# A change to a kernel

A Trainium2 kernel in raw Bass. Each change is traced through the code before it is run; then its result is given, and at the end why.

## The inputs

The reference program's inputs, by name, type and shape:

~~~text
x: float32 [50000, 256]
src: int32 [25000]
dst: int32 [25000]
edge_attr_3: float32 [25000, 3]
L0_gnn_W: float32 [8, 256, 256]
L0_gnn_att_src: float32 [8, 256]
L0_gnn_att_dst: float32 [8, 256]
L0_gnn_bias_gat: float32 [8, 256]
L0_gnn_gate_weights: float32 [8]
L0_gnn_ln_gamma: float32 [256]
L0_gnn_ln_beta: float32 [256]
L0_gnn_Wo: float32 [256, 256]
L0_gnn_bo: float32 [256]
L1_gnn_W1: float32 [3, 128]
L1_gnn_b1: float32 [128]
L1_gnn_W2: float32 [128, 1]
L1_gnn_b2: float32 [1]
L1_gnn_Wc: float32 [256, 256]
L1_gnn_bc: float32 [256]
~~~

## The kernel

This version passes the check below. Parts that the changes do not touch are left out, as marked.

~~~python
from contextlib import ExitStack
import numpy as np
import concourse.bass as bass
from concourse import mybir
FP32 = mybir.dt.float32
FP32R = mybir.dt.float32r
BF16 = mybir.dt.bfloat16
I32 = mybir.dt.int32
ALU = mybir.AluOpType
ACT = mybir.ActivationFunctionType
AX = mybir.AxisListType
P = 128
N = 50000
E = 25000
D = 256
A = D // P
H = 8
TB = 4
BLK = TB * P
EB = -(-E // BLK)
EP = EB * BLK
ET = EP // P
NB = 2 * -(-N // (2 * BLK))
NT = NB * TB
K = 14
C = EP // K
CT = C // P
SP_ROWS = H * K
RP = SP_ROWS + K
ROW = D + 4
# ... lines 31 to 34 left out
LAST_BASE = N - BLK
def pipeline(eng, units, unroll, depth, steps):
    most = max(lag for lag, _ in steps)
    head = unroll * (-(-(most + depth) // unroll))
    whole = units // unroll * unroll
    def peeled(turn):
        for lag, fn in steps:
            g = turn - lag
            if 0 <= g < units:
                fn(g, g % unroll, g // unroll)
    for turn in range(head):
        peeled(turn)
    with eng.Fori(head // unroll, whole // unroll) as j:
        for r in range(unroll):
            for lag, fn in steps:
                fn(j * unroll + (r - lag), (r - lag) % unroll, j + (r - lag) // unroll)
    for turn in range(whole, units + most):
        peeled(turn)
def wait_reuse(eng, sem, count):
    if not isinstance(count, int) or count > 0:
        eng.wait_ge(sem, count)
def hold(eng, sem, count, gate):
    if not isinstance(count, int):
        eng.wait_ge(sem, count)
        eng.sem_inc(gate, 1)
    elif count > 0:
        eng.wait_ge(sem, count)
def build(nc, x, edge_index_cols, edge_dst_cols, edge_next_cols, dst_runs, edge_attr_t,
          W, att_src, att_dst, bias_gat, gate_weights, gamma_cols, beta_cols, Wo, bo,
          W1, b1, W2, b2, Wc, bc, out, dbg=None):
    diff_t = nc.dram_tensor("diff_t", (EB, P, A * BLK), FP32).ap()
    scores = nc.dram_tensor("scores", (2 * H, EP), FP32).ap()
    edge_pre = nc.dram_tensor("edge_pre", (1, EP), FP32).ap()
    same_row = nc.dram_tensor("same_row", (K, C), BF16).ap()
    last_of = nc.dram_tensor("last_of", (N, 1), I32).ap()
    gat_tab = nc.dram_tensor("gat_tab", (EP, ROW), FP32).ap()
    x1_tab = nc.dram_tensor("x1_tab", (N, ROW), FP32).ap()
    gcn_tab = nc.dram_tensor("gcn_tab", (EP, ROW), FP32).ap()
    ctx = ExitStack()
    with ctx:
        def sb(name, shape, dt=FP32, stack=ctx):
            return stack.enter_context(nc.sbuf_tensor(name, shape, dt))
        used = []
        def sem(name):
            used.append(nc.alloc_semaphore(name))
            return used[-1]
        bank = [ctx.enter_context(nc.psum_tensor(f"bank{i}", [P, 512], FP32)) for i in range(8)]
        sp_gate = sem("sp_gate")
        pool_gate = sem("pool_gate")
        dve_gate = sem("dve_gate")
# ... lines 85 to 91 stand in the diff
        out_bias = sb("out_bias", [P, D])
        bc_parts = sb("bc_parts", [3, D], BF16)
# ... lines 94 to 126 left out
        SL = 4
# ... lines 128 to 142 left out
        with ExitStack() as ph:
# ... lines 144 to 176 left out
            with nc.Block() as block:
                @block.gpsimd
                def _(pool):
# ... lines 180 to 187 left out
                    def gather(b, s, q):
# ... lines 189 to 193 left out
                        for t in range(TB):
                            for rows, c in ((xs, t), (xd, TB + t)):
                                nc.gpsimd.indirect_dma_start(
                                    out=rows[:, s, t, :], out_offset=None, in_=x[:, :],
                                    in_offset=bass.IndirectOffsetOnAxis(ap=idx[:, s, c:c + 1], axis=0),
                                    bounds_check=N - 1, oob_is_err=False).then_inc(a_rows[s], 16)
# ... lines 200 to 202 left out
                def _(sp):
                    sp.dma_start(idx_cols[:, :, :], edge_index_cols.rearrange("p (b c) -> p b c", b=EB)).then_inc(s_idx, 16)
                    for to, of in v_loads:
                        sp.dma_start(to, of).then_inc(s_vload, 16)
                    for r in range(H + 1):
                        sp.dma_start(dseg[r * K:(r + 1) * K, :], dst_runs).then_inc(s_segload, 16)
                    def load_attr(b, s, q):
                        hold(sp, a_zps, b + 1 - SL, sp_gate)
                        sp.dma_start(attr[:, s, :], edge_attr_t[:, bass.ds(b * BLK, BLK)]).then_inc(a_attr[s], 16)
# ... lines 212 to 215 left out
                    def store_scores(b, s, q):
                        hold(sp, a_ssb, b + 1, sp_gate)
                        sp.dma_start(scores[:, bass.ds(b * BLK, BLK)], sc[:, s % 2, :]).then_inc(a_sout[s % 2], 16)
                        sp.dma_start(edge_pre[:, bass.ds(b * BLK, BLK)], pre[:, s % 2, :]).then_inc(a_sout[s % 2], 16)
# ... lines 220 to 224 left out
                def _(dve):
                    done = [0]
                    def link(ins):
                        done[0] += 1
                        ins.then_inc(s_prep, 1)
                        dve.wait_ge(s_prep, done[0])
                    def prepare():
# ... lines 232 to 244 left out
                        nc.vector.tensor_scalar(gsh[0:SP_ROWS, H:H + 1], gate_rows[0:SP_ROWS, :], gmax[0:SP_ROWS, 0:1], None,
                                                ALU.subtract).then_inc(s_gexp_in, 1)
# ... lines 247 to 266 left out
                    def evacuate(b, s, q):
# ... lines 268 to 271 left out
                        nc.vector.tensor_scalar(sc[:, s2, :], bank[5][0:2 * H, :], SLOPE, None, ALU.mult).then_inc(a_lrelu, 1)
# ... lines 273 to 315 left out
                def _(act):
                    for to, of in mlp_loads:
                        act.dma_start(to, of).then_inc(s_mlpload, 16)
# ... lines 319 to 321 left out
                    def evacuate(b, s, q):
# ... lines 323 to 326 left out
                        nc.scalar.activation(d_t[:, s, 1, :], bank[1][:, :], ACT.Copy).then_inc(a_dsb, 1)
                        act.wait_ge(a_xps, b + 1)
                        nc.scalar.activation(x_t[:, s, 0, :], bank[2][:, :], ACT.Copy)
                        nc.scalar.activation(x_t[:, s, 1, :], bank[3][:, :], ACT.Copy).then_inc(a_xsb, 1)
# ... lines 331 to 370 left out
        with s_ph as ph:
# ... lines 372 to 391 left out
            bet = sb("bet", [P, A], stack=ph)
            bet_bc = sb("bet_bc", [P, A, P], stack=ph)
# ... lines 394 to 399 stand in the diff
            none_yet = sb("none_yet", [80, N // 80], I32, stack=ph)
            dst_c = sb("dst_c", [P, ET], I32, stack=ph)
# ... lines 402 to 407 left out
            w_loads = [
                (bias_bc[:, :], bias_gat.rearrange("h d -> (h d)").partition_broadcast(P)),
# ... lines 410 to 412 left out
                (bo_row[:, :], bo.partition_broadcast(P)),
# ... lines 414 to 416 left out
            with nc.Block() as block:
                @block.sync
                def _(sp):
# ... lines 420 to 423 left out
                    for to, of in w_loads:
                        sp.dma_start(to, of).then_inc(s_wts, 16)
                    hold(sp, s_noedge, 1, sp_gate)
                    sp.dma_start(last_of.rearrange("(p c) o -> p (c o)", p=80), none_yet[:, :]).then_inc(s_nostore, 16)
                    hold(sp, s_same_in, 1, sp_gate)
                    sp.dma_start(same_row, same_bf[:, :]).then_inc(s_same_out, 16)
# ... lines 430 to 442 left out
                def _(pool):
                    done = [0]
                    def link(ins):
                        done[0] += 1
                        ins.then_inc(s_pool, 1)
                        pool.wait_ge(s_pool, done[0])
# ... lines 449 to 453 left out
                    for h in range(H):
# ... lines 455 to 457 left out
                        if h == 0:
                            link(nc.gpsimd.tensor_scalar(m1[:, :, :], wh, g, None, ALU.mult))
                            link(nc.gpsimd.tensor_scalar(bgat[:, :], bh, g, None, ALU.mult))
                        else:
                            link(nc.gpsimd.tensor_scalar(head_w[:, :, :], wh, g, None, ALU.mult))
                            link(nc.gpsimd.tensor_tensor(m1[:, :, :], m1[:, :, :], head_w[:, :, :], ALU.add))
                            link(nc.gpsimd.tensor_scalar(head_b[:, :], bh, g, None, ALU.mult))
                            link(nc.gpsimd.tensor_tensor(bgat[:, :], bgat[:, :], head_b[:, :], ALU.add))
# ... lines 466 to 471 stand in the diff
                        link(nc.gpsimd.tensor_scalar(bet_bc[:, a, :], ones[:, :], bet[:, a:a + 1], None, ALU.mult))
                    pool.sem_inc(s_wg, 1)
                    link(nc.gpsimd.tensor_copy(bc_16[:, 0, :], bc_one[:, :]))
                    link(nc.gpsimd.tensor_tensor(bc_rest[:, :], bc_one[:, :], bc_16[:, 0, :], ALU.subtract))
                    link(nc.gpsimd.tensor_copy(bc_16[:, 1, :], bc_rest[:, :]))
                    link(nc.gpsimd.tensor_tensor(bc_rest[:, :], bc_rest[:, :], bc_16[:, 1, :], ALU.subtract))
                    nc.gpsimd.tensor_copy(bc_16[:, 2, :], bc_rest[:, :]).then_inc(s_bc, 1)
                    pool.wait_ge(s_mean_sb, 1)
                    for a in range(A):
                        link(nc.gpsimd.tensor_tensor(cwo[:, a, :], wg[:, a, :], means[:, 0, :], ALU.subtract))
                    link(nc.gpsimd.tensor_tensor(out_bias[:, :], bo_row[:, :], means[:, 1, :], ALU.add))
                    pool.wait_ge(s_hi, 1)
                    link(nc.gpsimd.tensor_tensor(w_lo[:, :, :], w_sb[:, :, :], w_hi[:, :, :].bitcast(FP32), ALU.subtract))
                @block.scalar
                def _(act):
                    act.wait_ge(s_pen, 1)
                    nc.scalar.activation(pen_p[0:RP, :], same_p[0:RP, :], ACT.Identity, scale=HUGE, bias=huge_col[0:RP, 0:1]).then_inc(s_pen, 1)
                    nc.scalar.activation(pen_n[0:RP, :], same_n[0:RP, :], ACT.Identity, scale=HUGE, bias=huge_col[0:RP, 0:1]).then_inc(s_pen, 1)
                    nc.scalar.activation(same_bf[:, :], same_p[0:K, :], ACT.Copy).then_inc(s_same_in, 1)
                    act.wait_ge(s_pre_load, 16)
                    nc.scalar.activation(wpre[:, :], wpre[:, :], ACT.Exp, scale=-1.0).then_inc(s_wexp, 1)
                    nc.scalar.activation(w_hi[:, :, :], w_sb[:, :, :], ACT.Copy).then_inc(s_hi, 1)
# ... lines 494 to 508 left out
                def _(dve):
                    done = [0]
                    scans = [0]
                    def link(ins):
                        done[0] += 1
                        ins.then_inc(s_dve, 1)
                        dve.wait_ge(s_dve, done[0])
# ... lines 516 to 549 left out
                    nc.vector.tensor_tensor(run1[0:RP, :], s_edge[0:RP, :], run2[0:RP, :], ALU.subtract).then_inc(s_exp_in, 1)
                    nc.vector.tensor_tensor(work[0:RP, :], s_self[0:RP, :], run2[0:RP, :], ALU.subtract).then_inc(s_exp_in, 1)
# ... lines 552 to 559 left out
                    nc.vector.scalar_tensor_tensor(run1[0:RP, :], s_edge[0:RP, :], gate_rows[0:RP, 0:1], run2[0:RP, :],
                                                   ALU.mult, ALU.mult).then_inc(s_beta, 1)
                    for n, (j, m) in enumerate(GRP):
                        dve.wait_ge(s_cols, n + 1)
                        src = bank[2 + n % 2][:, :].rearrange("p (j r) -> p j r", r=P)
                        to = beta_cols_sb[:, :, :].rearrange("p h (k j) -> p j (h k)", j=CT)
                        nc.vector.tensor_copy(to[:, j:j + m, :], src[:, 0:m, 0:RP])
                        src = bank[4 + n % 2][:, :].rearrange("p (j r) -> p j r", r=P)
                        to = deg_inv[:, :].rearrange("p (k j) -> p j k", j=CT)
# ... lines 569 to 604 left out
                                                       ident[0:RP, 0:RP])
                        last.then_inc(s_cols, 1)
# ... lines 607 to 613 stand in the diff
        b_lo = sem("b_lo")
        b_u = sem("b_u")
# ... lines 616 to 623 left out
        b_pad = sem("b_pad")
        b_out = [sem(f"b_out{s}") for s in range(2)]
        b_idx = sem("b_idx")
# ... lines 627 to 632 stand in the diff
            acc = sb("acc", [P, 2, 2, D], stack=ph)
            gsum = sb("gsum_b", [P, 2, TB, D], stack=ph)
            pfx = sb("pfx", [P, 2, A, BLK], stack=ph)
            grow = sb("grow", [P, 2, TB, ROW], stack=ph)
            note = sb("note", [P, 2, 2 * TB], I32, stack=ph)
            with nc.Block() as block:
                @block.sync
                def _(sp):
                    def load(b, s, q):
                        hold(sp, b_lo, b - 1, sp_gate)
                        sp.dma_start(dt[:, s, :, :].rearrange("p a e -> p (a e)"),
                                     diff_t[bass.ds(b, 1), :, :].rearrange("o p c -> (o p) c")).then_inc(b_load[s], 16)
                        if isinstance(b, int) and b == 1:
                            sp.dma_start(mask[:, :], same_row.rearrange("k c -> (k c)").partition_broadcast(P)).then_inc(s_mask, 16)
                    def store(b, s, q):
                        hold(sp, b_rowsum, b + 1, sp_gate)
                        sp.dma_start(gat_tab[bass.ds(b * BLK, BLK), :].rearrange("(t p) c -> p t c", p=P),
                                     grow[:, s, :, :]).then_inc(b_out[s], 16)
                    pipeline(sp, EB, 2, 2, [(0, load), (4, store)])
                    hold(sp, b_out[0], 16 * ((EB + 1) // 2), sp_gate)
                    hold(sp, b_out[1], 16 * (EB // 2), sp_gate)
# ... lines 654 to 661 stand in the diff
                        nc.gpsimd.tensor_tensor(lo[:, s, :, :], dt[:, s, :, :], hi[:, s, :, :].bitcast(FP32), ALU.subtract
                                                ).then_inc(b_lo, 1)
                    def note_last(b, s, q):
                        hold(pool, b_noted[s], 16 * TB * q, pool_gate)
                        nc.gpsimd.tensor_copy(note[:, s, 0:TB], scatter_to[:, bass.ds(b * TB, TB)]).then_inc(b_idx, 1)
                        nc.gpsimd.tensor_copy(note[:, s, TB:2 * TB], edge_ids[:, bass.ds(b * TB, TB)]).then_inc(b_idx, 1)
                        hold(pool, b_idx, 2 * (b + 1), pool_gate)
                        for t in range(TB):
                            nc.gpsimd.indirect_dma_start(
                                out=last_of[:, :], out_offset=bass.IndirectOffsetOnAxis(ap=note[:, s, t:t + 1], axis=0),
                                in_=note[:, s, TB + t:TB + t + 1], in_offset=None,
                                bounds_check=N - 1, oob_is_err=False).then_inc(b_noted[s], 16)
                    def finish(b, s, q):
                        hold(pool, b_evac, b + 1, pool_gate)
                        nc.gpsimd.tensor_tensor(grow[:, s, :, 0:D], grow[:, s, :, 0:D],
                                                bgat[:, :].unsqueeze(1).to_broadcast([P, TB, D]), ALU.add)
                        nc.gpsimd.tensor_copy(grow[:, s, :, D:D + 1],
                                              dinv[:, bass.ds(b * TB, TB)].unsqueeze(2)).then_inc(b_rowsum, 1)
                    pipeline(pool, EB, 2, 2, [(0, split), (1, note_last), (4, finish)])
# ... lines 681 to 683 left out
                def _(act):
                    def split(b, s, q):
                        act.wait_ge(b_load[s], 16 * (q + 1))
                        wait_reuse(act, b_u, TB * NQ * (b - 1))
                        nc.scalar.activation(hi[:, s, :, :], dt[:, s, :, :], ACT.Copy).then_inc(b_hi, 1)
                    def init(b, s, q):
                        for t in range(TB):
                            act.wait_ge(b_u, TB * NQ * b + NQ * t + 1)
                            wait_reuse(act, b_sum, TB * b + t - 1)
                            for h in range(2):
                                last = nc.scalar.activation(acc[:, t % 2, h, :], bank[0][:, h * D:(h + 1) * D], ACT.Copy,
                                                            scale=beta_cols_sb[:, h, bass.ds(b * TB + t, 1)])
                            last.then_inc(b_init, 1)
                    def evacuate(b, s, q):
                        act.wait_ge(b_back, b + 1)
                        wait_reuse(act, b_out[s], 16 * q)
                        act.wait_ge(b_pad, 2)
# ... lines 701 to 706 left out
                def _(dve):
                    def accumulate(b, s, q):
                        for t in range(TB):
                            u = TB * b + t
                            for n in range(1, NQ):
# ... lines 712 to 715 left out
                                for h in range(2):
                                    if n > 1:
                                        dve.wait_ge(b_acc, 6 * u + 2 * n - 3 + h)
                                    nc.vector.scalar_tensor_tensor(
                                        acc[:, t % 2, h, :], bank[n][:, h * D:(h + 1) * D],
                                        beta_cols_sb[:, 2 * n + h, bass.ds(u, 1)], acc[:, t % 2, h, :],
                                        ALU.mult, ALU.add).then_inc(b_acc, 1)
# ... lines 723 to 736 left out
                    dve.wait_ge(b_pad, 2)
                    pipeline(dve, EB, 2, 2, [(1, accumulate), (2, scan)])
                @block.tensor
                def _(pe):
# ... lines 741 to 766 left out
                    def back(b, s, q):
                        pe.wait_ge(b_scan, b + 1)
                        wait_reuse(pe, b_evac, b)
                        for t in range(TB):
                            for a in range(A):
                                at = (t % 2) * D + a * P
                                last = nc.tensor.transpose(bank[6 + t // 2][:, at:at + P],
                                                           pfx[:, s, a, t * P:(t + 1) * P], ident[:, :])
                        last.then_inc(b_back, 1)
                    pipeline(pe, EB, 2, 2, [(1, products), (2, transpose), (3, back)])
        c_x = [sem(f"c_x{s}") for s in range(SL)]
        c_last = sem("c_last")
        c_last_rest = sem("c_last_rest")
        c_lidx = sem("c_lidx")
        c_fill = sem("c_fill")
        c_tmpl = sem("c_tmpl")
        c_rows = [sem(f"c_rows{s}") for s in range(SL)]
# ... lines 784 to 790 stand in the diff
        c_agg = sem("c_agg")
        c_rt = sem("c_rt")
# ... lines 793 to 796 left out
        c_y = sem("c_y")
# ... lines 798 to 801 left out
        c_shift = sem("c_shift")
        c_fin = sem("c_fin")
# ... lines 804 to 813 stand in the diff
            base = LAST_BASE if last else b * BLK
            return table[bass.ds(base, BLK), 0:width].rearrange("(p t) c -> p t c", p=P)
        def blocks(eng, depth, steps):
            most = max(lag for lag, _ in steps)
            head = SL * (-(-(most + depth) // SL))
            whole = NB // SL * SL
            assert whole < NB
            def peeled(turn):
                for lag, fn in steps:
                    g = turn - lag
                    if 0 <= g < NB:
                        fn(g, g % SL, g // SL, g == NB - 1)
# ... lines 826 to 830 left out
                        fn(j * SL + (r - lag), (r - lag) % SL, j + (r - lag) // SL, False)
            for turn in range(whole, NB + most):
# ... lines 833 to 843 stand in the diff
            xo = sb("xo", [P, SL, TB, ROW], stack=ph)
            st = sb("st", [P, 4, 6], stack=ph)
# ... lines 846 to 851 left out
            with nc.Block() as block:
                @block.sync
                def _(sp):
                    def load(b, s, q, last):
# ... lines 856 to 880 stand in the diff
                    hold(pool, c_tmpl, 4, pool_gate)
                    def gather(b, s, q, last):
                        hold(pool, c_fill, b + 1, pool_gate)
                        if isinstance(b, int):
                            pool.wait_ge(c_last, 16)
                            if b >= SL:
                                pool.wait_ge(c_last_rest, 32)
                        hold(pool, c_rows[s], 16 * TB * q, pool_gate)
                        nc.gpsimd.tensor_copy(lidx[:, s, :], last_sb[:, bass.ds(b, 1), :].rearrange("p o t -> p (o t)")
                                              ).then_inc(c_lidx, 1)
                        hold(pool, c_lidx, b + 1, pool_gate)
                        for t in range(TB):
                            nc.gpsimd.indirect_dma_start(
                                out=gin[:, s, t, :], out_offset=None, in_=gat_tab[:, :],
                                in_offset=bass.IndirectOffsetOnAxis(ap=lidx[:, s, t:t + 1], axis=0),
# ... lines 896 to 903 stand in the diff
                        hold(pool, c_out[s], 16 * q, pool_gate)
                        nc.gpsimd.tensor_copy(xo[:, s, :, D:D + 1], gin[:, s, :, D:D + 1]).then_inc(c_dinv, 1)
                    blocks(pool, SL, [(3, factor), (0, gather), (2, residual)])
                @block.tensor
                def _(pe):
# ... lines 909 to 925 stand in the diff
                        wait_reuse(pe, c_rt_sb, g - 1)
                        for a in range(A):
# ... lines 928 to 930 left out
                    def project(g, r, q):
                        pe.wait_ge(c_rt_sb, g + 1)
                        wait_reuse(pe, c_y, g - 1)
# ... lines 934 to 937 left out
                    pipeline(pe, NT, U, 2, [(0, x_transpose), (RES_LAG, residual), (RT_LAG, res_transpose), (OUT_LAG, project)])
                @block.scalar
                def _(act):
                    def refill(s):
                        nc.scalar.activation(gin[:, s, :, :], fill[:, :, :], ACT.Copy).then_inc(c_fill, 1)
# ... lines 943 to 948 left out
                    act.wait_ge(c_tmpl, 4)
                    for s in range(SL):
                        refill(s)
# ... lines 952 to 959 stand in the diff
                        nc.scalar.activation(rt[:, r % RT, :, :], bank[4 + r % 2][:, 0:D].rearrange("p (a e) -> p a e", a=A), ACT.Copy
                                             ).then_inc(c_rt_sb, 1)
# ... lines 962 to 971 left out
                    def finish(g, r, q):
# ... lines 973 to 976 left out
                        nc.scalar.activation(xo[:, s, t, 0:D], y[:, s, t, :], ACT.Identity, bias=shift[:, s, t:t + 1],
                                             scale=rstd2[:, s, t:t + 1]).then_inc(c_fin, 1)
                    pipeline(act, NT, U, U, [(0, x_evacuate), (RT_LAG, res_evacuate), (RT_LAG + 1, std), (OUT_LAG + 3, std2),
# ... lines 980 to 985 stand in the diff
                        if t == 0:
                            dve.wait_ge(c_rows[s], 16 * TB * (q + 1))
                        wait_reuse(dve, c_rt, g - 3)
                        nc.vector.tensor_tensor(res[:, r % 4, :], gin[:, s, t, 0:D], bank[2 + r % 2][:, 0:D], ALU.add
                                                ).then_inc(c_res_sb, 1)
                    def stats(g, r, q):
                        dve.wait_ge(c_res_sb, g + 1)
                        nc.vector.bn_stats(st[:, r % 4, :], res[:, r % 4, :]).then_inc(c_mv, 1)
                    def aggregate(g, r, q):
# ... lines 995 to 998 left out
                    def scale(g, r, q):
# ... lines 1000 to 1003 left out
                    def add_residual(g, r, q):
                        s, t = r // TB, r % TB
                        dve.wait_ge(c_o, g + 1)
                        if t == 0:
                            dve.wait_ge(c_rstd, SL * q + s + 1)
# ... lines 1009 to 1015 stand in the diff
                    def aggregate2(g, r, q):
# ... lines 1017 to 1020 left out
                    def scale2(g, r, q):
# ... lines 1022 to 1025 left out
                    def shifts2(g, r, q):
                        if r % TB == TB - 1:
                            s = r // TB
# ... lines 1029 to 1038 stand in the diff
        d_scaled = sem("d_scaled")
        d_t_ps = sem("d_t_ps")
        d_scan = sem("d_scan")
        d_back = sem("d_back")
        d_evac = sem("d_evac")
# ... lines 1044 to 1050 stand in the diff
            scaled = sb("scaled", [P, 2, TB, D], stack=ph)
            pfx = sb("pfx_d", [P, 2, A, BLK], stack=ph)
            trow = sb("trow", [P, 2, TB, ROW], stack=ph)
# ... lines 1054 to 1061 stand in the diff
                                              ).then_inc(d_idx, 1)
                        hold(pool, d_idx, b + 1, pool_gate)
                        for t in range(TB):
                            nc.gpsimd.indirect_dma_start(
                                out=xr[:, s, t, :], out_offset=None, in_=x1_tab[:, :],
                                in_offset=bass.IndirectOffsetOnAxis(ap=idx[:, s, t:t + 1], axis=0),
                                bounds_check=N - 1, oob_is_err=False).then_inc(d_rows[s], 16)
                    pipeline(pool, EB, SL, SL, [(0, gather)])
                @block.vector
                def _(dve):
                    def coefficient(b, s, q):
                        dve.wait_ge(d_rows[s], 16 * TB * (q + 1))
                        wait_reuse(dve, d_scaled, TB * (b - 1))
# ... lines 1075 to 1080 stand in the diff
                        for a in range(A):
                            last = nc.vector.tensor_tensor_scan(
                                pfx[:, s % 2, a, :], mask[:, bass.ds(b * BLK, BLK)], bank[a][:, :],
                                pfx[:, 1 - s % 2, a, BLK - 1:BLK], ALU.mult, ALU.add)
                        last.then_inc(d_scan, 1)
                    def factor(b, s, q):
# ... lines 1087 to 1092 stand in the diff
                def _(act):
                    def scale(b, s, q):
                        act.wait_ge(d_coef, b + 1)
                        wait_reuse(act, d_t_ps, b - 1)
                        for t in range(TB):
                            nc.scalar.activation(scaled[:, s % 2, t, :], xr[:, s, t, 0:D], ACT.Copy, scale=coef[:, s % 2, t:t + 1]
                                                 ).then_inc(d_scaled, 1)
# ... lines 1100 to 1106 stand in the diff
                        last.then_inc(d_evac, 1)
                    pipeline(act, EB, SL, SL, [(0, scale), (2, evacuate)])
                @block.tensor
                def _(pe):
# ... lines 1111 to 1118 left out
                    def back(b, s, q):
                        pe.wait_ge(d_scan, b + 1)
                        wait_reuse(pe, d_evac, b)
                        for t in range(TB):
                            for a in range(A):
                                at = (t % 2) * D + a * P
                                last = nc.tensor.transpose(bank[2 + t // 2][:, at:at + P],
                                                           pfx[:, s, a, t * P:(t + 1) * P], ident[:, :])
                        last.then_inc(d_back, 1)
# ... lines 1128 to 1139 stand in the diff
        e_lidx = sem("e_lidx")
        e_fill = sem("e_fill")
        e_tmpl = sem("e_tmpl")
# ... lines 1143 to 1155 left out
        with ExitStack() as ph:
            xin = sb("x1in", [P, SL, TB, D], stack=ph)
            lidx = sb("lidx_e", [P, SL, TB], I32, stack=ph)
            fill = sb("fill_e", [P, TB, ROW], stack=ph)
# ... lines 1160 to 1163 left out
            xo = sb("xo_e", [P, SL, TB, D], stack=ph)
# ... lines 1165 to 1168 left out
            with nc.Block() as block:
                @block.sync
                def _(sp):
                    def load(b, s, q, last):
                        hold(sp, e_y, TB * (b + 1 - SL), sp_gate)
                        sp.dma_start(xin[:, s, :, :], node_rows(x1_tab, b, D, last)).then_inc(e_x[s], 16)
                    def store(b, s, q, last):
                        hold(sp, e_fin, TB * (b + 1), sp_gate)
                        if last:
                            hold(sp, e_out[s - 1], 16 * (q + 1), sp_gate)
                        sp.dma_start(node_rows(out, b, D, last), xo[:, s, :, :]).then_inc(e_out[s], 16)
                    blocks(sp, SL, [(0, load), (OUT_BEHIND - 1, store)])
                    for s in range(SL):
                        hold(sp, e_out[s], 16 * len(range(s, NB, SL)), sp_gate)
                @block.gpsimd
                def _(pool):
# ... lines 1185 to 1191 stand in the diff
                        nc.gpsimd.tensor_copy(lidx[:, s, :], last_sb[:, bass.ds(b, 1), :].rearrange("p o t -> p (o t)")
                                              ).then_inc(e_lidx, 1)
                        hold(pool, e_lidx, b + 1, pool_gate)
                        for t in range(TB):
                            nc.gpsimd.indirect_dma_start(
                                out=gin[:, s, t, :], out_offset=None, in_=gcn_tab[:, :],
                                in_offset=bass.IndirectOffsetOnAxis(ap=lidx[:, s, t:t + 1], axis=0),
                                bounds_check=EP - 1, oob_is_err=False).then_inc(e_rows[s], 16)
# ... lines 1200 to 1218 left out
                def _(act):
                    def refill(s):
                        nc.scalar.activation(gin[:, s, :, :], fill[:, :, :], ACT.Copy).then_inc(e_fill, 1)
# ... lines 1222 to 1225 left out
                    act.wait_ge(e_tmpl, 2)
# ... lines 1227 to 1238 left out
                    def finish(g, r, q):
# ... lines 1240 to 1243 left out
                        nc.scalar.activation(xo[:, s, t, :], y[:, s, t, :], ACT.Identity, bias=shift[:, s, t:t + 1],
                                             scale=rstd[:, s, t:t + 1]).then_inc(e_fin, 1)
                    pipeline(act, NT, U, U, [(0, evacuate), (7, std), (1, refill_used), (13, finish)])
                @block.vector
                def _(dve):
                    def mix_rows(g, r, q):
# ... lines 1250 to 1254 left out
                        nc.vector.scalar_tensor_tensor(mix[:, r % 4, :], xin[:, s, t, :], gin[:, s, t, D:D + 1],
                                                       gin[:, s, t, 0:D], ALU.mult, ALU.add).then_inc(e_mix, 1)
                    def add_residual(g, r, q):
                        s, t = r // TB, r % TB
                        dve.wait_ge(e_o, g + 1)
                        if t == 0:
                            wait_reuse(dve, e_fin, g + TB - U)
                        nc.vector.tensor_tensor(y[:, s, t, :], xin[:, s, t, :], bank[2 + r % 4][:, 0:D], ALU.add).then_inc(e_y, 1)
                    def stats(g, r, q):
                        dve.wait_ge(e_y, g + 1)
                        nc.vector.bn_stats(st[:, r % 4, :], y[:, r // TB, r % TB, :]).then_inc(e_mv, 1)
                    def aggregate(g, r, q):
# ... lines 1267 to 1270 left out
                    def scale(g, r, q):
# ... lines 1272 to 1275 left out
                    def shifts(g, r, q):
                        if r % TB == TB - 1:
                            s = r // TB
                            dve.wait_ge(e_rstd, SL * q + s + 1)
                            nc.vector.scalar_tensor_tensor(shift[:, s, :], mv[:, s, :, 0], -1.0, rstd[:, s, :],
                                                           ALU.mult, ALU.mult).then_inc(e_shift, 1)
# ... lines 1282 to 1315 left out
~~~

## The check

Each version is built for the chip and then run in the instruction-level simulator with its race detector on. The run must end, and the outputs must be finite and agree with the reference within bounds. A version can fail by a data race, a semaphore race, a deadlock, NaN or inf, wrong values, a read of memory that it has not written, or a refusal by the build. The simulator fills memory that was never written with NaN and refuses most reads of bytes that still belong to an earlier tile.

## Change 1, to the kernel above

~~~diff
--- before.py
+++ after.py
@@ -85,7 +85,8 @@
         ident = sb("ident", [P, P])
         one = sb("one", [1, 1])
         eps_col = sb("eps_col", [P, 1])
-        m1 = sb("m1", [P, A, D])
+        m1_hi = sb("m1_hi", [P, A, D], FP32R)
+        m1_lo = sb("m1_lo", [P, A, D], FP32R)
         cwo = sb("cwo", [P, A, D])
         wc = sb("wc", [P, A, D])
         bgat = sb("bgat", [P, D])
@@ -394,6 +395,7 @@
             ones = sb("ones", [P, P], stack=ph)
             mean_m = sb("mean_m", [P, P], stack=ph)
             bo_row = sb("bo_row", [P, D], stack=ph)
+            m1 = sb("m1", [P, A, D], stack=ph)
             head_w = sb("head_w", [P, A, D], stack=ph)
             head_b = sb("head_b", [P, D], stack=ph)
             means = sb("means", [P, 2, D], stack=ph)
@@ -466,6 +468,8 @@
                     for a in range(A):
                         link(nc.gpsimd.tensor_tensor(m1[:, a, a * P:(a + 1) * P], m1[:, a, a * P:(a + 1) * P],
                                                      ident[:, :], ALU.add))
+                    link(nc.gpsimd.tensor_copy(m1_hi[:, :, :], m1[:, :, :]))
+                    link(nc.gpsimd.tensor_tensor(m1_lo[:, :, :], m1[:, :, :], m1_hi[:, :, :].bitcast(FP32), ALU.subtract))
                     pool.wait_ge(s_wot_sb, 1)
                     for a in range(A):
                         link(nc.gpsimd.tensor_scalar(wg[:, a, :], wot[:, a, :], gam[:, a:a + 1], None, ALU.mult))
@@ -607,7 +611,6 @@
         early.close()
         nc.clear_and_free_semaphores(used)
         nc.all_engine_barrier()
-        mask = sb("mask", [P, EP], BF16)
         s_mask = sem("s_mask")
         b_load = [sem(f"b_load{s}") for s in range(2)]
         b_hi = sem("b_hi")
@@ -627,6 +630,7 @@
         b_noted = [sem(f"b_noted{s}") for s in range(2)]
         NQ = H // 2
         with ExitStack() as ph:
+            mask = sb("mask", [P, EP], BF16, stack=ph)
             dt = sb("dt", [P, 2, A, BLK], stack=ph)
             hi = sb("hi", [P, 2, A, BLK], FP32R, stack=ph)
             lo = sb("lo", [P, 2, A, BLK], FP32R, stack=ph)
@@ -654,8 +658,8 @@
                     hold(sp, s_mask, 16, sp_gate)
                 @block.gpsimd
                 def _(pool):
-                    nc.gpsimd.memset(grow[:, :, :, :], 0.0).then_inc(b_pad, 1)
-                    nc.gpsimd.memset(pfx[:, :, :, :], 0.0).then_inc(b_pad, 1)
+                    nc.gpsimd.memset(grow[:, :, :, D:ROW], 0.0).then_inc(b_pad, 1)
+                    nc.gpsimd.memset(pfx[:, 1, :, BLK - 1:BLK], 0.0).then_inc(b_pad, 1)
                     def split(b, s, q):
                         hold(pool, b_hi, b + 1, pool_gate)
                         hold(pool, b_u, TB * NQ * (b - 1), pool_gate)
@@ -784,7 +788,8 @@
         c_xb = sem("c_xb")
         c_dinv = sem("c_dinv")
         c_xt = sem("c_xt")
-        c_xt_sb = sem("c_xt_sb")
+        c_xt_hi = sem("c_xt_hi")
+        c_xt_lo = sem("c_xt_lo")
         c_res = sem("c_res")
         c_res_sb = sem("c_res_sb")
         c_mv = sem("c_mv")
@@ -804,10 +809,10 @@
         c_out = [sem(f"c_out{s}") for s in range(SL)]
         U = SL * TB
         RT = 8
-        RES_LAG = 2
-        RT_LAG = 4
-        OUT_LAG = 10
-        FIN_LAG = 19
+        RES_LAG = 3
+        RT_LAG = 5
+        OUT_LAG = 11
+        FIN_LAG = 20
         OUT_BEHIND = 7
         last_sb = sb("last_sb", [P, NB, TB], I32)
         def node_rows(table, b, width, last):
@@ -833,11 +838,12 @@
                 peeled(turn)
         with ExitStack() as ph:
             xin = sb("xin", [P, SL, TB, D], stack=ph)
-            xb = sb("xb", [P, 2, TB, D], stack=ph)
+            xb = sb("xb", [P, SL, TB, D], stack=ph)
             lidx = sb("lidx", [P, SL, TB], I32, stack=ph)
             fill = sb("fill", [P, TB, ROW], stack=ph)
             gin = sb("gin", [P, SL, TB, ROW], stack=ph)
-            xt = sb("xt", [P, 4, A, P], stack=ph)
+            xt_hi = sb("xt_hi", [P, 4, A, P], FP32R, stack=ph)
+            xt_lo = sb("xt_lo", [P, 4, A, P], FP32R, stack=ph)
             res = sb("res", [P, 4, D], stack=ph)
             rt = sb("rt", [P, RT, A, P], stack=ph)
             y = sb("y", [P, SL, TB, D], stack=ph)
@@ -856,25 +862,25 @@
                         hold(sp, c_xb, b + 1 - SL, sp_gate)
                         hold(sp, c_xt, TB * (b + 1 - SL), sp_gate)
                         sp.dma_start(xin[:, s, :, :], node_rows(x, b, D, last)).then_inc(c_x[s], 16)
+                        if isinstance(b, int) and b == 0:
+                            for b0, b1, done in ((0, SL, c_last), (SL, NB - 1, c_last_rest)):
+                                sp.dma_start(last_sb[:, b0:b1, :], last_of[b0 * BLK:b1 * BLK, :]
+                                             .rearrange("(b p t) o -> p b (t o)", p=P, t=TB)).then_inc(done, 16)
+                            sp.dma_start(last_sb[:, NB - 1, :], last_of[LAST_BASE:N, :].rearrange("(p t) o -> p (t o)", p=P)
+                                         ).then_inc(c_last_rest, 16)
                     def store(b, s, q, last):
                         hold(sp, c_fin, TB * (b + 1), sp_gate)
                         hold(sp, c_dinv, b + 1, sp_gate)
                         if last:
                             hold(sp, c_out[s - 1], 16 * (q + 1), sp_gate)
                         sp.dma_start(node_rows(x1_tab, b, ROW, last), xo[:, s, :, :]).then_inc(c_out[s], 16)
-                    for b0, b1 in ((0, SL), (SL, NB - 1)):
-                        sp.dma_start(last_sb[:, b0:b1, :], last_of[b0 * BLK:b1 * BLK, :]
-                                     .rearrange("(b p t) o -> p b (t o)", p=P, t=TB)
-                                     ).then_inc(c_last if b0 == 0 else c_last_rest, 16)
-                    sp.dma_start(last_sb[:, NB - 1, :], last_of[LAST_BASE:N, :].rearrange("(p t) o -> p (t o)", p=P)
-                                 ).then_inc(c_last_rest, 16)
                     blocks(sp, SL, [(0, load), (OUT_BEHIND, store)])
                     for s in range(SL):
                         hold(sp, c_out[s], 16 * len(range(s, NB, SL)), sp_gate)
                 @block.gpsimd
                 def _(pool):
-                    nc.gpsimd.memset(xo[:, :, :, :], 0.0).then_inc(c_tmpl, 1)
-                    nc.gpsimd.memset(fill[:, :, :], 0.0).then_inc(c_tmpl, 1)
+                    nc.gpsimd.memset(xo[:, :, :, D:ROW], 0.0).then_inc(c_tmpl, 1)
+                    nc.gpsimd.memset(fill[:, :, D:ROW], 0.0).then_inc(c_tmpl, 1)
                     hold(pool, c_tmpl, 2, pool_gate)
                     nc.gpsimd.memset(fill[:, :, D:D + 1], 1.0).then_inc(c_tmpl, 1)
                     nc.gpsimd.tensor_copy(fill[:, :, 0:D], bgat[:, :].unsqueeze(1).to_broadcast([P, TB, D])).then_inc(c_tmpl, 1)
@@ -896,8 +902,8 @@
                                 bounds_check=EP - 1, oob_is_err=False).then_inc(c_rows[s], 16)
                     def residual(b, s, q, last):
                         hold(pool, c_x[s], 16 * (q + 1), pool_gate)
-                        hold(pool, c_y, TB * (b - 1), pool_gate)
-                        nc.gpsimd.tensor_tensor(xb[:, s % 2, :, :], xin[:, s, :, :],
+                        hold(pool, c_y, TB * (b + 1 - SL), pool_gate)
+                        nc.gpsimd.tensor_tensor(xb[:, s, :, :], xin[:, s, :, :],
                                                 out_bias[:, :].unsqueeze(1).to_broadcast([P, TB, D]), ALU.add).then_inc(c_xb, 1)
                     def factor(b, s, q, last):
                         hold(pool, c_rows[s], 16 * TB * (q + 1), pool_gate)
@@ -909,17 +915,20 @@
                     def x_transpose(g, r, q):
                         if r % TB == 0:
                             pe.wait_ge(c_x[r // TB], 16 * (q + 1))
-                        wait_reuse(pe, c_xt_sb, g - 1)
+                        wait_reuse(pe, c_xt_lo, g - 1)
                         for a in range(A):
                             last = nc.tensor.transpose(bank[r % 2][:, a * P:(a + 1) * P],
                                                        xin[:, r // TB, r % TB, a * P:(a + 1) * P], ident[:, :])
                         last.then_inc(c_xt, 1)
                     def residual(g, r, q):
-                        pe.wait_ge(c_xt_sb, g + 1)
+                        pe.wait_ge(c_xt_hi, g + 1)
+                        pe.wait_ge(c_xt_lo, g + 1)
                         wait_reuse(pe, c_res_sb, g - 1)
                         for a in range(A):
-                            last = nc.tensor.matmul(bank[2 + r % 2][:, 0:D], xt[:, r % 4, a, :], m1[:, a, :],
-                                                    start=a == 0, stop=a == A - 1)
+                            to = bank[2 + r % 2][:, 0:D]
+                            nc.tensor.matmul(to, xt_hi[:, r % 4, a, :], m1_hi[:, a, :], start=a == 0, stop=False)
+                            nc.tensor.matmul(to, xt_hi[:, r % 4, a, :], m1_lo[:, a, :], start=False, stop=False)
+                            last = nc.tensor.matmul(to, xt_lo[:, r % 4, a, :], m1_hi[:, a, :], start=False, stop=a == A - 1)
                         last.then_inc(c_res, 1)
                     def res_transpose(g, r, q):
                         pe.wait_ge(c_res_sb, g + 1)
@@ -952,8 +961,8 @@
                     def x_evacuate(g, r, q):
                         act.wait_ge(c_xt, g + 1)
                         wait_reuse(act, c_res, g - 3)
-                        nc.scalar.activation(xt[:, r % 4, :, :], bank[r % 2][:, 0:D].rearrange("p (a e) -> p a e", a=A), ACT.Copy
-                                             ).then_inc(c_xt_sb, 1)
+                        nc.scalar.activation(xt_hi[:, r % 4, :, :], bank[r % 2][:, 0:D].rearrange("p (a e) -> p a e", a=A),
+                                             ACT.Copy).then_inc(c_xt_hi, 1)
                     def res_evacuate(g, r, q):
                         act.wait_ge(c_rt, g + 1)
                         wait_reuse(act, c_o, g + 1 - RT)
@@ -980,6 +989,10 @@
                                              (RT_LAG + 3, refill_used), (FIN_LAG, finish)])
                 @block.vector
                 def _(dve):
+                    def x_low(g, r, q):
+                        dve.wait_ge(c_xt_hi, g + 1)
+                        nc.vector.tensor_tensor(xt_lo[:, r % 4, :, :], bank[r % 2][:, 0:D].rearrange("p (a e) -> p a e", a=A),
+                                                xt_hi[:, r % 4, :, :].bitcast(FP32), ALU.subtract).then_inc(c_xt_lo, 1)
                     def add_rows(g, r, q):
                         s, t = r // TB, r % TB
                         dve.wait_ge(c_res, g + 1)
@@ -1009,7 +1022,7 @@
                             dve.wait_ge(c_xb, SL * q + s + 1)
                             wait_reuse(dve, c_fin, g + TB - U)
                         nc.vector.scalar_tensor_tensor(y[:, s, t, :], bank[6 + r % 2][:, 0:D], rstd[:, s, t:t + 1],
-                                                       xb[:, s % 2, t, :], ALU.mult, ALU.add).then_inc(c_y, 1)
+                                                       xb[:, s, t, :], ALU.mult, ALU.add).then_inc(c_y, 1)
                     def stats2(g, r, q):
                         dve.wait_ge(c_y, g + 1)
                         nc.vector.bn_stats(st2[:, r % 4, :], y[:, r // TB, r % TB, :]).then_inc(c_mv2, 1)
@@ -1029,10 +1042,10 @@
                             dve.wait_ge(c_rstd2, SL * q + s + 1)
                             nc.vector.scalar_tensor_tensor(shift[:, s, :], mv2[:, s, :, 0], -1.0, rstd2[:, s, :],
                                                            ALU.mult, ALU.mult).then_inc(c_shift, 1)
-                    y_lag = OUT_LAG - RES_LAG
-                    pipeline(dve, NT, U, U, [(0, add_rows), (y_lag, add_residual), (1, stats), (y_lag + 1, stats2),
-                                             (2, aggregate), (y_lag + 2, aggregate2), (4, scale), (y_lag + 4, scale2),
-                                             (y_lag + 5, shifts2)])
+                    pipeline(dve, NT, U, U, [(1, x_low), (RES_LAG, add_rows), (OUT_LAG, add_residual),
+                                             (RES_LAG + 1, stats), (OUT_LAG + 1, stats2),
+                                             (RES_LAG + 2, aggregate), (OUT_LAG + 2, aggregate2),
+                                             (RES_LAG + 4, scale), (OUT_LAG + 4, scale2), (OUT_LAG + 5, shifts2)])
         d_idx = sem("d_idx")
         d_rows = [sem(f"d_rows{s}") for s in range(SL)]
         d_coef = sem("d_coef")
@@ -1044,7 +1057,9 @@
         d_fac = sem("d_fac")
         d_pad = sem("d_pad")
         d_out = [sem(f"d_out{s}") for s in range(2)]
+        d_mask = sem("d_mask")
         with ExitStack() as ph:
+            mask = sb("mask_d", [P, EP], BF16, stack=ph)
             idx = sb("idx_d", [P, SL, TB], I32, stack=ph)
             xr = sb("xr", [P, SL, TB, ROW], stack=ph)
             coef = sb("coef", [P, 2, TB], stack=ph)
@@ -1054,8 +1069,6 @@
             with nc.Block() as block:
                 @block.gpsimd
                 def _(pool):
-                    nc.gpsimd.memset(trow[:, :, :, :], 0.0).then_inc(d_pad, 1)
-                    nc.gpsimd.memset(pfx[:, :, :, :], 0.0).then_inc(d_pad, 1)
                     def gather(b, s, q):
                         hold(pool, d_scaled, TB * (b + 1 - SL), pool_gate)
                         nc.gpsimd.tensor_copy(idx[:, s, :], idx_cols[:, bass.ds(b, 1), 0:TB].rearrange("p o c -> p (o c)")
@@ -1075,6 +1088,8 @@
                         nc.vector.tensor_tensor(coef[:, s % 2, :], beta_cols_sb[:, H, bass.ds(b * TB, TB)], xr[:, s, :, D], ALU.mult
                                                 ).then_inc(d_coef, 1)
                     def scan(b, s, q):
+                        if isinstance(b, int):
+                            dve.wait_ge(d_mask, 16 if b < SL else 32)
                         dve.wait_ge(d_t_ps, b + 1)
                         wait_reuse(dve, d_back, b - 1)
                         wait_reuse(dve, d_scan, b)
@@ -1087,6 +1102,8 @@
                         wait_reuse(dve, d_out[s % 2], 16 * (2 * q + s // 2))
                         nc.vector.tensor_copy(trow[:, s % 2, :, D:D + 1], deg_inv[:, bass.ds(b * TB, TB)].unsqueeze(2)
                                               ).then_inc(d_fac, 1)
+                    nc.vector.memset(trow[:, :, :, D:ROW], 0.0).then_inc(d_pad, 1)
+                    nc.vector.memset(pfx[:, 1, :, BLK - 1:BLK], 0.0).then_inc(d_pad, 1)
                     dve.wait_ge(d_pad, 2)
                     pipeline(dve, EB, SL, SL, [(0, coefficient), (1, scan), (2, factor)])
                 @block.scalar
@@ -1100,7 +1117,6 @@
                     def evacuate(b, s, q):
                         act.wait_ge(d_back, b + 1)
                         wait_reuse(act, d_out[s % 2], 16 * (2 * q + s // 2))
-                        act.wait_ge(d_pad, 1)
                         for half in range(2):
                             last = nc.scalar.activation(trow[:, s % 2, 2 * half:2 * half + 2, 0:D],
                                                         bank[2 + half][:, :].rearrange("p (t d) -> p t d", d=D), ACT.Copy)
@@ -1128,12 +1144,16 @@
                     pipeline(pe, EB, 2, 2, [(0, transpose), (1, back)])
                 @block.sync
                 def _(sp):
+                    edges = same_row.rearrange("k c -> (k c)")
+                    for e0, e1 in ((0, SL * BLK), (SL * BLK, EP)):
+                        sp.dma_start(mask[:, e0:e1], edges[e0:e1].partition_broadcast(P)).then_inc(d_mask, 16)
                     def store(b, s, q):
                         hold(sp, d_evac, b + 1, sp_gate)
                         hold(sp, d_fac, b + 1, sp_gate)
                         sp.dma_start(gcn_tab[bass.ds(b * BLK, BLK), :].rearrange("(t p) c -> p t c", p=P),
                                      trow[:, s, :, :]).then_inc(d_out[s], 16)
                     pipeline(sp, EB, 2, 2, [(0, store)])
+                    hold(sp, d_mask, 32, sp_gate)
                     hold(sp, d_out[0], 16 * ((EB + 1) // 2), sp_gate)
                     hold(sp, d_out[1], 16 * (EB // 2), sp_gate)
         e_x = [sem(f"e_x{s}") for s in range(SL)]
@@ -1185,7 +1205,6 @@
                     nc.gpsimd.memset(fill[:, :, :], 0.0).then_inc(e_tmpl, 1)
                     hold(pool, e_tmpl, 1, pool_gate)
                     nc.gpsimd.memset(fill[:, :, D:D + 1], 1.0).then_inc(e_tmpl, 1)
-                    hold(pool, e_tmpl, 2, pool_gate)
                     def gather(b, s, q, last):
                         hold(pool, e_fill, b + 1, pool_gate)
                         hold(pool, e_rows[s], 16 * TB * q, pool_gate)
~~~

### Trace

**Step 1, the diff in order.**
- Setup: `m1` becomes persistent `m1_hi`, `m1_lo` (FP32R, 2048 bytes per partition each). A scratch `m1` moves into the weights phase.
- Pool in the weights phase: two linked instructions form the high and low parts.
- `mask` (50,176 bytes) moves from the outer stack into the b phase.
- b phase memsets shrink to `grow[..., D:ROW]` and `pfx[:, 1, :, BLK-1:BLK]`.
- c semaphores: `c_xt_sb` splits into `c_xt_hi` and `c_xt_lo`. Lags become 3, 5, 11, 20.
- c buffers: `xb` has 4 slots, `xt` splits in two.
- c sync: the `last_sb` loads move behind load 0.
- c pool: memsets shrink to `D:ROW`; the `c_y` wait is loosened to `TB * (b + 1 - SL)`.
- c PE: three FP32R matmuls per half. c scalar writes `xt_hi`; c vector gains `x_low`, and its lags are rewritten.
- d: own `mask`, semaphore `d_mask`, two loads. The memsets move to Vector, and the scalar `d_pad` wait goes.
- e: pool's `hold(pool, e_tmpl, 2, ...)` goes.

**Step 2, m1 split.** Are the bytes written before they are read? `link` waits after each instruction, so `m1_hi` is complete before the subtract reads it. PE reads both parts in a later block. The copy into FP32R and the subtract into FP32R on Pool have the same operand forms as `w_lo`. `start` is true only on the first matmul at a=0 and `stop` only on the last at a=1, so the six products accumulate in one group.

**Step 3, b memsets.** Which pfx bytes are read before any scan writes them? Scan 0 uses s=0; the d scan, whose lines are printed, starts from `pfx[:, 1 - s % 2, a, BLK - 1:BLK]`, slot 1, last column. The memset covers that column; b's own scan lines are left out. `grow` columns D to D+3 are zeroed; 0:D is read by `finish` after `b_evac`. Vector and Scalar both still wait for `b_pad` 2.

**Step 4, xt slots and banks 0 and 1.** Does PE overwrite a bank that Vector still reads? Transpose g waits for `c_xt_lo` g-1, so `x_low`(g-2) is done, and that one followed `c_xt_hi` for g-2. For g=2 the count is 1: tile 0 is finished in bank 0. Scalar and Vector are ordered by `dve.wait_ge(c_xt_hi, g + 1)`, so no bank collision arises.
Slot g%4: Scalar waits for `c_res` g-3, so residual(g-4) is done. `x_low` inherits this through `c_xt_hi`. For g=4 that is `c_res` 1, tile 0.
`x_low` has one PSUM and one SBUF input, which is legal on Vector.

**Step 5, is there a cycle among the new lags?** At turn T PE needs `x_low`(T-2), from Vector turn T-1, then `x_low`(T-3), then `add_rows`(T-5), from Vector turn T-2. Vector turn T-1 needs `x_evacuate`(T-2), at Scalar turn T-2, and residual(T-4) and project(T-12), both at PE turn T-1. Scalar's std at lag 6 needs aggregate at lag 5; scale at lag 7 follows std. std2 at lag 14 needs aggregate2 at 13; scale2 is at 15. Project 11 meets `add_residual` 11. For t=0 of block k, `add_residual` at turn 4k+11 needs the scale of 4k+3, at turn 4k+10. No cycle shows.
Vector's head is 16*ceil(32/16)=32; Scalar's is 16*ceil(36/16)=48. The in-loop tiles start at 16 and 28, so no loop count is nonpositive. The last tile, 391, drains in the peeled tail through `units + most`.

**Step 6, xb and stores.** Residual b needs `c_y` 4(b-3), meaning block b-4 is wholly consumed. Slot b%4 is free then; for b=4 that is `c_y` 4. Sync's store(b-4) at turn b+3 follows load(b+3), which needs `c_xb` b+1-1+... .

**Step 7, correction of that count.** load(b+3) waits for `c_xb` (b+3)+1-4 = b, so blocks through b-1. Pool reaches residual(b-1) at turn b+1, after gather(b+1), which needs the refill for block b-3. That comes from Scalar turn 4(b-3)+3+8 = 4b-1, earlier than finish(4b) at 4b+20. This closes.

**Step 8, c loads and templates.** `c_last` has one DMA and is waited to 16; `c_last_rest` has two and is waited to 32. Both are full counts, reached after load 0, which has no gather dependency. `fill` column D is rewritten after `c_tmpl` 2, and 0:D by the copy; Scalar waits for 4. `xo` 0:D comes from `finish`.

**Step 9, space.** In c the departed 50,176 bytes exceed the added xb (8,192), xt (4,096) and m1 (2,048). In d the mask is merely moved. The early phases grow by 2 to 4 KiB, with totals left out.

**Step 10, d memsets.** Does removing `act.wait_ge(d_pad, 1)` expose the tile? Scalar writes `trow` 0:D while Vector's memset covers `D:ROW`: disjoint bytes. The store waits for `d_evac` and `d_fac`; `d_fac` follows Vector's `d_pad` 2 wait. That orders the padding too.

**Step 11, d_mask.** Who fills `mask[:, 0:2048]` before scan 0? Sync issues, with no wait between:
`for e0, e1 in ((0, SL * BLK), (SL * BLK, EP))`, each DMA with `.then_inc(d_mask, 16)`.
DMA 1 covers 2048 columns, DMA 2 covers 23,040. Vector runs `dve.wait_ge(d_mask, 16 if b < SL else 32)`.
At scans 0 to 3 the wait is for 16 while up to 32 increments are in flight. Does the Sync queue order them? The Trainium skill's DMA page says completion is not FIFO per issuing engine, that each participating engine posts its own +1, and that two in-flight DMAs sharing one semaphore can fill the count before the first has landed. Eight increments of each would meet 16 with part of the first range missing.
Could scan 0 be held otherwise until both land? Its other waits are `d_t_ps` (gather, coefficient, scale, transpose) and reuse counts. None concerns the mask; Sync's own `hold(sp, d_mask, 32)` comes after the stores. So the wait at 16 can be met by different increments. Scan 4 waits for 32 and is sound, as are the loop scans, since the head is 4*ceil(6/4)=8 turns and covers scans 0 to 6.

**Step 12, e.** Pool's gather still waits for `e_fill`, raised by Scalar after `e_tmpl` 2. The removed wait is covered.

**Step 13, weighing.** Everything up to the d phase closes on printed lines. The remaining fault is the partial wait on `d_mask`, present whatever the timing. It is a semaphore ambiguity first, with the read of unlanded mask bytes as its consequence. The version should be rejected as a semaphore race, unless the detector treats one queue's DMAs as ordered.

Verdict before the run: it fails with a semaphore race (chance of passing: 17 in 100).

### Result

The version failed with a semaphore race.

~~~text
SemaphoreRace: DVE (I-8319) waits for semaphore $176 d_mask >= 16, which can be met by SP (I-8877) (incremented it to 16) and also by SP (I-8878) (incremented it to 32): on hardware the wait may pass after either.
~~~

## Trying a fix

Step 11 found this fault. The message's `d_mask >= 16` is the wait of scans 0 to 3; SP I-8877 and I-8878 are the two mask loads. The repair gives each load its own semaphore, so that 16 names one whole DMA.

~~~diff
--- before.py
+++ after.py
@@ -1059,4 +1059,5 @@
         d_out = [sem(f"d_out{s}") for s in range(2)]
         d_mask = sem("d_mask")
+        d_mask_rest = sem("d_mask_rest")
         with ExitStack() as ph:
             mask = sb("mask_d", [P, EP], BF16, stack=ph)
@@ -1090,5 +1091,7 @@
                     def scan(b, s, q):
                         if isinstance(b, int):
-                            dve.wait_ge(d_mask, 16 if b < SL else 32)
+                            dve.wait_ge(d_mask, 16)
+                            if b >= SL:
+                                dve.wait_ge(d_mask_rest, 16)
                         dve.wait_ge(d_t_ps, b + 1)
                         wait_reuse(dve, d_back, b - 1)
@@ -1146,6 +1149,6 @@
                 def _(sp):
                     edges = same_row.rearrange("k c -> (k c)")
-                    for e0, e1 in ((0, SL * BLK), (SL * BLK, EP)):
-                        sp.dma_start(mask[:, e0:e1], edges[e0:e1].partition_broadcast(P)).then_inc(d_mask, 16)
+                    for e0, e1, done in ((0, SL * BLK, d_mask), (SL * BLK, EP, d_mask_rest)):
+                        sp.dma_start(mask[:, e0:e1], edges[e0:e1].partition_broadcast(P)).then_inc(done, 16)
                     def store(b, s, q):
                         hold(sp, d_evac, b + 1, sp_gate)
@@ -1154,5 +1157,6 @@
                                      trow[:, s, :, :]).then_inc(d_out[s], 16)
                     pipeline(sp, EB, 2, 2, [(0, store)])
-                    hold(sp, d_mask, 32, sp_gate)
+                    hold(sp, d_mask, 16, sp_gate)
+                    hold(sp, d_mask_rest, 16, sp_gate)
                     hold(sp, d_out[0], 16 * ((EB + 1) // 2), sp_gate)
                     hold(sp, d_out[1], 16 * (EB // 2), sp_gate)
~~~

Each semaphore now counts one DMA, so 16 means that its whole range has landed. Scans 0 to 3 read columns below 2048; scans 4 to 6 wait for the rest before the loop starts. No buffer grows, and one semaphore is added. The remaining risk is a fault that the first message hid, in the rest of the d phase or the changed e phase, or wrong values; the printed counts close, so passing is likely. Chance of passing: 87 in 100.

The patched version passed the check.

The pass confirms that splitting the semaphore removes the race. Each wait now takes the full count of a single DMA, so the patch cures the fault; the patched version was not run on a chip. It keeps both loads in flight together and the early start of scans 0 to 3, and so gives up nothing of the change. The repeated `d_mask` wait from scan 4 on adds no order. The printed lines show no other place to mend.

## Why change 1 failed

The deciding rule is in the Trainium skill's DMA page: completion is not FIFO per issuing engine, and two DMAs in flight on one semaphore can fill a count before the first has landed. Before the change one DMA loaded all of `mask` in the b phase, and Sync held `s_mask` at 16, its full count, before that block ended. A chip would be exposed too: scans 0 to 3 could read mask columns below 2048 that have not landed (not run).

The trace in hindsight. The forecast was right. Step 11 decided it: it set the wait for 16 against two unordered DMAs of 16 each, and checked that none of scan 0's other waits closes the gap. Two sentences overreach, neither on the verdict: step 2 gives the Pool copy into FP32R the operand form of `w_lo`, which is a subtract, and step 13 says that everything up to the d phase closes on printed lines. Step 6 stops at an unfinished count, "b+1-1+...", which step 7 completes as b.

The result settles step 13's reservation that the detector might treat one queue's DMAs as ordered: for this wait it does not take the increments of the two mask loads as ordered. The patched version's pass supports, for the simulator, the closings of steps 2 to 10 and 12. Step 3 on b's scan, step 5 on the std and scale waits, step 7 on the refill and step 9 on the early totals rested partly on left-out lines.

To carry over. When one load is split into several DMAs so that early consumers can start on the first part, check each wait for a partial count: every increment of that semaphore that the wait does not count must be ordered after the wait, or after the increments that it counts. Where neither holds, give the first part a semaphore of its own. Issue order on one queue does not make the first 16 belong to the first DMA.
